# Graph network layer: normalised node updates, edge messages and sorted segment sums

A Trainium2 kernel in raw Bass, and a series of changes to it. Each change is traced through the code, then its result is given.

Each engine has its own program in one block, and explicit semaphores order them. After the edge tables are built, a net phase works in groups of four quads: SP loads scalars into `n_sct`, PE multiplies in `net_mm`, ACT fills `n_hid` in `net_silu`, and SP stores the result to `hid_tab`. Phase 1 then interleaves dense tiles of 1024 rows with edge quads of four 128-edge tiles, in a `step` function on every engine, and later phases finish the node and edge sums. Most working buffers come in twos or fours, and a writer waits on the semaphore count that shows the last reader of its buffer to be done. The `At` class turns a loop position into those counts, such as `u.times(2, 2)`.

## The inputs

The reference program's inputs, by name, type and shape:

~~~text
x: float32 [100000, 160]
src: int32 [25000]
dst: int32 [25000]
edge_attr_4: float32 [25000, 4]
edge_attr_8: float32 [25000, 8]
node_vec1: float32 [100000, 1]
L0_gnn_sc_w0: float32 [64, 64]
L0_gnn_sc_w1: float32 [32, 32]
L0_gnn_lin1_w0: float32 [64, 64]
L0_gnn_lin1_w1: float32 [32, 32]
L0_gnn_fc_w1: float32 [8, 64]
L0_gnn_fc_w2: float32 [64, 192]
L0_gnn_lin2_w0: float32 [96, 64]
L0_gnn_lin2_w1: float32 [96, 32]
L0_gnn_lin3_w: float32 [96, 1]
L1_gnn_W1: float32 [64, 64]
L1_gnn_W2: float32 [32, 64]
L1_gnn_W3: float32 [64, 32]
L1_gnn_W4: float32 [32, 32]
L1_gnn_W5: float32 [32, 32]
L1_gnn_Ws: float32 [64, 64]
L1_gnn_Wv: float32 [32, 32]
~~~

## The kernel

This version passes the check below. Parts that the changes do not touch are left out, as marked.

~~~python
from contextlib import ExitStack
import concourse.bass as bass
from concourse import mybir
P = 128
GD = 8
GQ = 4
D = 160
DS, DU, DV = 64, 32, 96
XW = D + 1
EW = 6
SW = 8
CW = D + 1
EPS = 1e-5
FAR = 1 << 20
W_SC, W_L1, W_FC1, W_FC2, W_R1, W_R2, W_R3 = 0, 416, 832, 1088, 1472, 1569, 1730
W_W1T, W_W2T, W_W3T, W_W4T, W_W5T = 1795, 1859, 1955, 2019, 2115
W_WS, W_WVK, W_WV, W_WVA, W_WVB, W_END = 2211, 2275, 2371, 2403, 2499, 2595
U_C, U_A, U_D, U_B = 0, 32, 97, 193
U_SEG = 2 * P
class At:
    def __init__(self, i, c, period=4):
        self.i, self.c, self.period = i + c // period, c % period, period
    def __add__(self, n):
        return At(self.i, self.c + n, self.period)
    def __sub__(self, n):
        return At(self.i, self.c - n, self.period)
    def times(self, m, plus=0):
        return self.i * (self.period * m) + (self.c * m + plus)
    def over(self, k, m=1, plus=0):
        return self.i * (self.period // k * m) + (self.c // k * m + plus)
    def mod(self, k):
        return self.c % k
    def within(self, count):
        return not isinstance(self.i, int) or 0 <= self.i * self.period + self.c < count
def wait(eng, sem, value):
    if not (isinstance(value, int) and value <= 0):
        eng.wait_ge(sem, value)
def gnn_kernel(nc, xa, src, dst, dst_rows, number, edges_in, scalars_in, scalars_t_in, wpack, out):
    f32, i32 = mybir.dt.float32, mybir.dt.int32
    ALU, ACT, AX = mybir.AluOpType, mybir.ActivationFunctionType, mybir.AxisListType
    N = xa.shape[0]
    T = src.shape[1]
    Q = T // GQ
    UROWS = P * GD
    U = -(-N // UROWS)
    assert U == 2 * Q and Q % 4 == 1 and Q >= 13
    TA = min(T, P)
    def scratch(name, shape, dt=f32):
        return nc.dram_tensor(name, shape, dt).ap()
# ... lines 50 to 60 left out
    CH = GQ * P
# ... lines 62 to 66 left out
    NU = U - 1
# ... lines 68 to 73 left out
    with ExitStack() as ctx:
        def sb(name, shape, dt=f32):
            return ctx.enter_context(nc.sbuf_tensor(name, shape, dt))
        def two(name, shape, dt=f32):
            return [sb(f"{name}{i}", shape, dt) for i in range(2)]
        def four(name, shape, dt=f32):
            return [sb(f"{name}{i}", shape, dt) for i in range(4)]
        def sem(name):
            return ctx.enter_context(nc.semaphore(name))
        def sem2(name):
            return [sem(f"{name}{i}") for i in range(2)]
        bank = [ctx.enter_context(nc.psum_tensor(f"bank{i}", [P, 512], f32)) for i in range(8)]
# ... lines 86 to 107 left out
        k_ed = sb("k_ed", [P, GQ, EW])
        k_sc = sb("k_sc", [P, GQ, SW])
        k_row = sb("k_row", [P, CH], i32)
        k_rnum = sb("k_rnum", [P, CH])
        k_less = sb("k_less", [P, GQ])
        k_rank = sb("k_rank", [P, GQ])
        k_tile = sb("k_tile", [P, GQ])
        k_pos = sb("k_pos", [P, GQ])
        k_put = sb("k_put", [P, GQ], i32)
        x_all = sb("x_all", [P, 4 * GD * XW])
        x_in = [x_all[:, i * GD * XW:(i + 1) * GD * XW] for i in range(4)]
        k_cmp = x_all[:, 2 * GD * XW:2 * GD * XW + GQ * CH].rearrange("p (c f) -> p c f", c=GQ)
        eps = sb("eps", [P, 1])
        minus_half = sb("minus_half", [P, GQ])
        st1, st2 = four("st1", [P, GD, 3]), two("st2", [P, GD, 3])
        sd1, sd2 = four("sd1", [P, GD]), two("sd2", [P, GD])
        inv1, inv2 = four("inv1", [P, GD]), two("inv2", [P, GD])
        scl1, nmr2 = four("scl1", [P, GD]), two("nmr2", [P, GD])
        hb = two("hb", [P, GD * P])
        hr = two("hr", [P, GD * 32])
        hT = two("hT", [P, 512])
        hR = two("hR", [P, P])
        x1 = two("x1", [P, GD * D])
        h1 = two("h1", [P, GD * D])
        yo = two("yo", [P, GD * D])
        i_src = two("i_src", [P, GQ], i32)
        i_dst = four("i_dst", [P, GQ], i32)
        scly = two("scly", [P, 3 * GQ])
        i_put = two("i_put", [P, GQ], i32)
# ... lines 137 to 140 left out
        carry = two("carry", [P, GQ * P])
        x_e = two("x_e", [P, GQ * XW])
        h_e = sb("h_e", [P, GQ * P])
        hr_e = sb("hr_e", [P, GQ * 32])
        part2 = two("part2", [P, GQ * D])
        eT = two("eT", [P, 512])
        eR = two("eR", [P, P])
        g_e = two("g_e", [P, D + DV])
        feat = two("feat", [P, 512])
        fT = two("fT", [P, 512])
        xr = two("xr", [P, CW])
        v_e = two("v_e", [P, CW])
        tot = two("tot", [P, GQ * CW])
        n_sct = [t[0:GQ * SW, 0:CH] for t in yo]
        n_hid = [t[:, 0:GQ * 2 * P] for t in x1]
        x_q = [x_all[:, i * GQ * XW:(i + 1) * GQ * XW] for i in range(4)]
        cv = [c[:, :] for c in two("cv", [P, GQ * CW])] + [hb[i][:, 0:GQ * CW] for i in range(2)]
        trig = [two(f"trig{n}", [P, 2 * GQ]) for n in range(8)]
        st_e = two("st_e", [P, GQ, 3])
        sd_e = two("sd_e", [P, GQ])
        inv_e = two("inv_e", [P, GQ])
        scl_e = two("scl_e", [P, GQ])
        s_w = sem("weights_loaded")
        s_tab_in = sem("edge_tables_loaded")
        s_fill = sem("table_edges_filled")
        s_id = sem("identity_built")
# ... lines 167 to 181 left out
        s_rows = sem("edge_rows_copied")
        k_own = sem("sort_keys_loaded")
        k_chunk = sem("sort_chunk_loaded")
        k_z = sem("sort_count_cleared")
        k_step = sem("sort_count_steps")
        k_ps = sem("sort_place_steps")
        k_sct = sem("sort_rows_scattered")
        k_sct2 = sem("sorted_scalars_transposed")
        k_go = sem("sort_quad_may_start")
        k_tab = sem("sorted_tables_loaded")
        n_row = 64 if T > P else 32
        block = ctx.enter_context(nc.Block())
        n_in = sem2("net_scalars_loaded")
        n_mm = sem("net_products_done")
        n_act = sem("net_hidden_ready")
        n_st = sem2("net_hidden_stored")
        d_in = [sem(f"x_loaded{i}") for i in range(4)]
        d_ln1 = sem("dense_moments1")
        d_sq1 = sem("dense_root1_ready")
        d_cen = sem("dense_centred")
        d_tr = sem("dense_h_transposed")
        d_hT = sem("dense_hT_copied")
        d_mm = sem("dense_product_done")
        d_scl = sem("dense_scale_ready")
        d_nmr = sem("dense_norm2_ready")
        d_x1 = sem("dense_x1_ready")
# ... lines 208 to 274 left out
        m_z = sem("p3_first_carry_cleared")
        def x3(t, w, g):
            return t[:, :].rearrange("p (g f) -> p g f", g=g, f=w)
        def stat(st, n, k):
            return st[:, 0:n, k]
        def ed(par, t, a, b):
            return q_ed[par][:, t * EW + a:t * EW + b]
        def bc_mid(ap, n):
            return ap.unsqueeze(1).to_broadcast([P, n, ap.shape[1]])
        def bc_last(ap, n):
            return ap.unsqueeze(2).to_broadcast([P, ap.shape[1], n])
        @block.sync
        def _(sp):
# ... lines 288 to 291 left out
            sp.dma_start(t_src[:, :], src).then_inc(s_src_in, 16)
            sp.dma_start(wp[:, :], wpack).then_inc(s_w, 16)
            sp.wait_ge(s_fill, 2)
            def load_rows(rows, signal):
# ... lines 296 to 301 left out
            for u in range(2):
                sp.dma_start(x_in[u], x_u[u]).then_inc(d_in[u], 16)
            sp.dma_start(edges.rearrange("p t f -> p (t f)"), edges_in.rearrange("p t f -> p (t f)")).then_inc(s_rows, 16)
            sp.dma_start(scalars_t.rearrange("q f p -> (q f) p"), scalars_t_in.rearrange("q f p -> (q f) p")).then_inc(s_rows, 16)
# ... lines 306 to 329 left out
                                 dst_sorted.rearrange("p (q c) -> q c p", c=GQ)[a],
                                 allow_slow_non_contiguous=True).then_inc(k_sct2, 16)
                    for t in range(GQ):
                        sp.dma_start(scalars_t.rearrange("q (c f) p -> q c f p", c=GQ)[a, t],
                                     scalars_sorted.rearrange("p (q c) f -> q c f p", c=GQ)[a, t],
                                     allow_slow_non_contiguous=True).then_inc(k_sct2, 16)
                sp.wait_ge(k_sct2, 16 * (T + Q))
                load_rows(row_tab, k_tab)
            sp.wait_ge(s_rows, 48)
            NB = -(-Q // GQ)
            def net_load(g):
                n = min(GQ, Q - g * GQ)
                wait(sp, n_mm, 2 * (g - 1))
                sp.dma_start(n_sct[g % 2][:, 0:n * P].rearrange("f (q p) -> f q p", p=P),
                             scalars_t[g * GQ:g * GQ + n].rearrange("q f p -> f q p")).then_inc(n_in[g % 2], 16)
            def net_store(g):
                n = min(GQ, Q - g * GQ)
                sp.wait_ge(n_act, 2 * g + 2)
                sp.dma_start(hid_tab[g * GQ:g * GQ + n].rearrange("q p f -> p q f"),
                             n_hid[g % 2][:, 0:n * 2 * P].rearrange("p (q f) -> p q f", f=2 * P)).then_inc(n_st[g % 2], 16)
            net_load(0)
            net_load(1)
            sp.wait_ge(s_car, 1)
            sp.dma_start(carry_tab[0:TA, :], c_row[0][0:TA, :]).then_inc(s_car_out, 16)
            if T > P:
                sp.dma_start(carry_tab[P:T, :], c_row[1][0:T - P, :]).then_inc(s_car_out, 16)
            for g in range(NB):
                net_store(g)
                if g + 2 < NB:
                    net_load(g + 2)
            for j in range(2):
                sp.wait_ge(n_st[j], 16 * ((NB + 1 - j) // 2))
            sp.wait_ge(s_car_out, n_row // 2)
            sp.wait_ge(s_cz, 1)
            def x_load(u, last=False):
                wait(sp, d_x1, u.times(4, -12))
                sp.dma_start(x_in[u.mod(4)], x_l if last else x_u[u.times(1)]).then_inc(d_in[u.mod(4)], 16)
            def dense_store(u, last=False):
                j = u.mod(2)
                if last:
                    sp.wait_ge(d_sth[1 - j], 16 * (U // 2))
                    sp.wait_ge(d_sto[1 - j], 16 * (U // 2))
                sp.wait_ge(d_h1, u.times(2, 2))
                sp.dma_start(h_l if last else h_u[u.times(1)], h1[j][:, :]).then_inc(d_sth[j], 16)
                sp.wait_ge(d_y, u.times(2, 2))
                sp.dma_start(o_l if last else o_u[u.times(1)], yo[j][:, :]).then_inc(d_sto[j], 16)
            def p1_hidden(q):
                j = q.mod(2)
                wait(sp, e_pw, q.times(GQ, -GQ))
                sp.dma_start(q_hid[j][:, :], hid_tab[q.times(1)]).then_inc(e_hid[j], 16)
            def p1_tables(q):
                j = q.mod(2)
                wait(sp, e_v, q.times(GQ, -GQ))
                sp.dma_start(q_ed[j][:, :], ed_q[q.times(1)]).then_inc(e_tb[j], 16)
                sp.dma_start(q_row[j][:, :], row_q[q.times(1)].partition_broadcast(P)).then_inc(e_tb[j], 16)
            def p1_carry(q):
                j = q.mod(2)
                wait(sp, e_seg, q.times(GQ, -GQ))
                sp.dma_start(carry[j][P - 1:P, :], carry_q[q.times(1)].unsqueeze(0)).then_inc(e_ca[j], 16)
            def p1_store(q):
                sp.wait_ge(e_tot, q.times(GQ, GQ))
                sp.dma_start(sum_tab[q.times(1)], tot[q.mod(2)][:, :]).then_inc(e_st[q.mod(2)], 16)
            def step(v, last=False, laststore=False):
                q = At(v.i, v.c // 2, 2)
                if v.within(U) and (v - 2).within(U):
                    x_load(v, last)
                if v.mod(2) == 0 and q.within(Q):
                    p1_tables(q)
                if v.mod(2) == 1 and q.within(Q):
                    p1_carry(q)
                    p1_hidden(q)
                if (v - 4).within(U):
                    dense_store(v - 4, laststore)
                if v.mod(2) == 1 and (q - 2).within(Q):
                    p1_store(q - 2)
# ... lines 405 to 414 left out
            def p2_sums(q):
                wait(sp, r_x1, q.times(2, -6))
                sp.dma_start(cv[q.mod(4)], sum_tab[q.times(1)]).then_inc(r_cv[q.mod(4)], 16)
            def p2_store(q):
                sp.wait_ge(r_y, q.times(1, 1))
                sp.dma_start(y_tab[q.times(1)], yo[q.mod(2)][:, 0:GQ * D]).then_inc(r_sty[q.mod(2)], 16)
            def p2_step(v):
                if (v - 1).within(Q):
                    p2_sums(v - 1)
                if (v - 6).within(Q):
                    p2_store(v - 6)
# ... lines 426 to 439 left out
            def p3_y(q):
                j = q.mod(2)
                wait(sp, m_o, q.times(GQ, -GQ))
                sp.dma_start(x1[j][:, 0:GQ * D], y_tab[q.times(1)]).then_inc(m_y[j], 16)
# ... lines 444 to 459 left out
        def _(pool):
            nc.gpsimd.memset(t_next[:, :], N + 5).then_inc(s_fill, 1)
            nc.gpsimd.memset(t_last[0][:, :], -1)
            nc.gpsimd.memset(t_last[1][:, :], -1).then_inc(s_fill, 1)
            nc.gpsimd.memset(eps[:, :], EPS)
            nc.gpsimd.memset(minus_half[:, :], -0.5)
            nc.gpsimd.memset(ones[:, :], 1.0).then_inc(s_ones, 1)
            pool.wait_ge(s_ones, 1)
            nc.gpsimd.memset(ident[:, :], 0.0).then_inc(s_id, 1)
            pool.wait_ge(s_id, 1)
            nc.gpsimd.affine_select(out=ident[:, :], in_=ident[:, :], compare_op=ALU.not_equal, fill=1.0, base=0,
                                    pattern=[[-1, P]], channel_multiplier=1).then_inc(s_id, 1)
            def gather(rows, into, width, index, signal):
                pool.sem_inc(s_turn, 1)
                for t in range(GQ):
                    nc.gpsimd.indirect_dma_start(
                        into[:, t * width:(t + 1) * width], None, rows,
                        bass.IndirectOffsetOnAxis(ap=index[:, t:t + 1], axis=0)).then_inc(signal, 16)
            def scatter_tile(rows, tile, index, t, signal):
                pool.sem_inc(s_turn, 1)
                nc.gpsimd.indirect_dma_start(
                    rows, bass.IndirectOffsetOnAxis(ap=index[:, t:t + 1], axis=0), tile, None,
                    bounds_check=N - 1, oob_is_err=False).then_inc(signal, 16)
# ... lines 483 to 499 left out
            for j in range(2):
                nc.gpsimd.memset(carry[j][:, :], 0.0)
            nc.gpsimd.memset(tot[1][:, :], 0.0).then_inc(s_cz, 1)
            def index_copy(into, table, q, signal):
                nc.gpsimd.tensor_copy(into[:, :], table[:, bass.ds(q.times(GQ), GQ)]).then_inc(signal, 1)
                pool.wait_ge(signal, q.times(1, 1))
            def p1_gather(q):
                j = q.mod(2)
                wait(pool, e_g[j], q.over(2, 64))
                index_copy(i_src[j], t_src, q, e_ix)
                wait(pool, e_cen, q.times(1, -1))
                wait(pool, e_scl, q.times(4, -4))
                gather(xa, x_e[j], XW, i_src[j], e_g[j])
            def dense_y(u):
                j = u.mod(2)
                for h in range(2):
                    pool.wait_ge(d_h1, u.times(2, h + 1))
                    if h == 0:
                        wait(pool, d_sto[j], u.over(2, 16))
                    a, b = h * GQ * D, (h + 1) * GQ * D
                    nc.gpsimd.tensor_tensor(yo[j][:, a:b], x1[j][:, a:b], h1[j][:, a:b], ALU.add).then_inc(d_y, 1)
            def dense_scale(u):
                j = u.mod(4)
                pool.wait_ge(d_scl, u.times(2, 1))
                nc.gpsimd.tensor_tensor(scl1[j][:, :], inv1[j][:, :], x3(x_in[j], XW, GD)[:, :, D], ALU.mult).then_inc(d_scl, 1)
            def centre(into, rest, rows, st, g, signal):
                x = x3(rows, XW, g)
                nc.gpsimd.tensor_tensor(x3(into, P, g), x[:, :, 32:D], bc_last(stat(st, g, 1), P), ALU.subtract)
                nc.gpsimd.tensor_tensor(x3(rest, 32, g), x[:, :, 0:32], bc_last(stat(st, g, 1), 32),
                                        ALU.subtract).then_inc(signal, 1)
            def p1_centre(q):
                pool.wait_ge(e_ln, q.times(1, 1))
                wait(pool, e_tr, q.times(1))
                centre(h_e, hr_e, x_e[q.mod(2)], st_e[q.mod(2)], GQ, e_cen)
            def p1_scale(q):
                j = q.mod(2)
                nc.gpsimd.tensor_scalar(sd_e[j][:, :], stat(st_e[j], GQ, 2), 1.0 / D, EPS, ALU.mult, ALU.add).then_inc(e_scl, 1)
                pool.wait_ge(e_scl, q.times(4, 1))
                nc.gpsimd.tensor_tensor(inv_e[j][:, :], sd_e[j][:, :], minus_half[:, :], ALU.pow).then_inc(e_scl, 1)
                wait(pool, e_gg, q.times(GQ, -GQ))
                pool.wait_ge(e_scl, q.times(4, 2))
                nc.gpsimd.tensor_tensor(scl_e[j][:, :], inv_e[j][:, :], x3(x_e[j], XW, GQ)[:, :, D], ALU.mult).then_inc(e_scl, 1)
                pool.wait_ge(e_scl, q.times(4, 3))
                pool.wait_ge(e_tb[j], q.over(2, 32, 32))
                nc.gpsimd.tensor_tensor(scly[j][:, :].rearrange("p (t i) -> p t i", i=3), bc_last(scl_e[j][:, :], 3),
                                        x3(q_ed[j], EW, GQ)[:, :, 1:4], ALU.mult).then_inc(e_scl, 1)
            def step(w):
                q = At(w.i, w.c // 2, 2)
                if (w - 1).within(U):
                    dense_scale(w - 1)
                if w.mod(2) == 0 and (q + 1).within(Q):
                    p1_gather(q + 1)
                if (w - 3).within(U):
                    dense_y(w - 3)
                if w.mod(2) == 1 and (q + 1).within(Q):
                    p1_centre(q + 1)
                    p1_scale(q + 1)
            pool.wait_ge(s_src_in, 16)
            p1_gather(At(0, 0, 2))
            p1_centre(At(0, 0, 2))
            p1_scale(At(0, 0, 2))
            for w in range(4):
# ... lines 562 to 567 left out
            def p2_gather(q):
                k = q.mod(4)
                wait(pool, r_g[k], q.over(4, 64))
                index_copy(i_dst[k], t_gat, q, r_ix)
                wait(pool, r_x1, q.times(2, -6))
                gather(xa, x_q[k], XW, i_dst[k], r_g[k])
            def p2_scatter(q):
                j = q.mod(2)
                wait(pool, r_put[j], q.over(2, 64))
                index_copy(i_put[j], t_put, q, r_px)
                pool.wait_ge(r_h1, q.times(1, 1))
                for t in range(GQ):
                    scatter_tile(h1_all, h1[j][:, t * D:(t + 1) * D], i_put[j], t, r_put[j])
            def p2_step(w):
                if w.within(Q):
                    p2_gather(w)
                if (w - 4).within(Q):
                    p2_scatter(w - 4)
# ... lines 586 to 600 left out
            def p3_gather(n):
                j, t = n.c // GQ % 2, n.mod(4)
                if t == 0:
                    wait(pool, m_g[j], n.over(8, 64))
                    index_copy(i_src[j], t_src, At(n.i, n.c // GQ, 2), m_ix)
                wait(pool, m_ft, n.times(1, -7))
                wait(pool, m_ss, n.times(1, -7))
                pool.sem_inc(s_turn, 1)
                nc.gpsimd.indirect_dma_start(
                    h1[j][:, t * D:(t + 1) * D], None, h1_all,
                    bass.IndirectOffsetOnAxis(ap=i_src[j][:, t:t + 1], axis=0)).then_inc(m_g[j], 16)
            def p3_scatter(n):
                j, t = n.c // GQ % 2, n.mod(4)
                if t == 0:
                    wait(pool, m_put[j], n.over(8, 64))
                    index_copy(i_put[j], t_put, At(n.i, n.c // GQ, 2), m_px)
                pool.wait_ge(m_o, n.times(1, 1))
# ... lines 618 to 633 left out
        def _(act):
            def dense_h1(u, h):
                j = u.mod(2)
                act.wait_ge(d_nmr, u.times(2, 2))
                wait(act, d_y, u.times(2, h - 3))
                wait(act, d_sth[j], u.over(2, 16))
                for k in range(h * GQ, (h + 1) * GQ):
                    ins = nc.scalar.activation(h1[j][:, k * D:(k + 1) * D], x1[j][:, k * D:(k + 1) * D], ACT.Relu,
                                               bias=nmr2[j][:, k:k + 1], scale=inv2[j][:, k:k + 1])
                ins.then_inc(d_h1, 1)
            def root(into, st, n, signal):
                nc.scalar.activation(into[:, 0:n], stat(st, n, 2), ACT.Sqrt, bias=eps[:, :],
                                     scale=1.0 / D).then_inc(signal, 1)
            def dense_root1(u):
                act.wait_ge(d_ln1, u.times(1, 1))
                wait(act, d_scl, u.times(2, -7))
                root(sd1[u.mod(4)], st1[u.mod(4)], GD, d_sq1)
            def dense_root2(u):
                act.wait_ge(d_ln2, u.times(1, 1))
                wait(act, d_nmr, u.times(2, -3))
                root(sd2[u.mod(2)], st2[u.mod(2)], GD, d_sq2)
            def dense_copy(u, h):
                act.wait_ge(d_tr, u.times(2, h + 1))
                wait(act, d_mm, u.times(4, 2 * h - 2))
                nc.scalar.activation(hT[h][:, :], bank[0][:, :], ACT.Relu)
                nc.scalar.activation(hR[h][:, :], bank[1][:, 0:P], ACT.Relu).then_inc(d_hT, 1)
            def net_silu(g):
                n = min(GQ, Q - g * GQ)
                for h in range(2):
                    act.wait_ge(n_mm, 2 * g + h + 1)
                    wait(act, n_st[g % 2], 16 * (g // 2))
                    nc.scalar.activation(
# ... lines 666 to 668 left out
            def p1_copy(q):
                act.wait_ge(e_tr, q.times(1, 1))
                wait(act, e_pw, q.times(GQ, -GQ))
                nc.scalar.activation(eT[q.mod(2)][:, :], bank[4][:, :], ACT.Relu)
                nc.scalar.activation(eR[q.mod(2)][:, :], bank[1][:, P:2 * P], ACT.Relu).then_inc(e_hT, 1)
            def p1_rest(n):
                act.wait_ge(e_u, n.times(1, 1))
                wait(act, e_v, n.times(1, -1))
                nc.scalar.activation(xr[n.mod(2)][:, 0:65], bank[7][:, U_B:U_B + 65], ACT.Copy).then_inc(e_xb, 1)
            def p1_source(n):
                act.wait_ge(e_pw, n.times(1, 1))
                j, t = n.c // GQ % 2, n.mod(4)
                act.wait_ge(e_scl, n.over(4, 4, 4))
                wait(act, e_ft, n.times(1, -1))
                g, b = g_e[n.mod(2)], bank[5 + n.mod(2)]
# ... lines 684 to 688 left out
            def p1_total(n):
                act.wait_ge(e_seg, n.times(1, 1))
                j, t = n.c // GQ % 2, n.mod(4)
                if t == 0:
                    wait(act, e_st[j], n.over(8, 16))
                nc.scalar.activation(tot[j][:, t * CW:(t + 1) * CW], bank[1][:, U_SEG:U_SEG + CW],
                                     ACT.Copy).then_inc(e_tot, 1)
            def p1_feat_t(n):
                act.wait_ge(e_ftr, n.times(1, 1))
                wait(act, e_u, n.times(1, -1))
                nc.scalar.activation(fT[n.mod(2)][:, 0:384], bank[4][:, 0:384], ACT.Copy).then_inc(e_fte, 1)
# ... lines 700 to 709 left out
            def step(u):
                q = At(u.i, u.c // 2, 2)
                odd = u.mod(2) == 1
                if (u - 2).within(U):
                    dense_root2(u - 2)
                if u.within(U):
                    dense_root1(u)
                slot(u, 0)
                if u.within(U):
                    dense_copy(u, 0)
                if (u - 2).within(U):
                    dense_h1(u - 2, 0)
                if odd and (q + 1).within(Q):
                    p1_copy(q + 1)
                slot(u, 1)
                if u.within(U):
                    dense_copy(u, 1)
                if (u - 2).within(U):
                    dense_h1(u - 2, 1)
# ... lines 729 to 738 left out
            def p2_h1(q):
                j = q.mod(2)
                act.wait_ge(r_nmr, q.times(2, 2))
                wait(act, r_y, q.times(1, -1))
                wait(act, r_put[j], q.over(2, 64))
                for t in range(GQ):
                    ins = nc.scalar.activation(h1[j][:, t * D:(t + 1) * D], x1[j][:, t * D:(t + 1) * D], ACT.Relu,
                                               bias=nmr2[j][:, t:t + 1], scale=inv2[j][:, t:t + 1])
                ins.then_inc(r_h1, 1)
            def p2_copy(q):
                act.wait_ge(r_tr, q.times(1, 1))
                wait(act, r_mm, q.times(1))
                nc.scalar.activation(eT[0][:, :], bank[0][:, :], ACT.Relu)
                nc.scalar.activation(eR[0][:, :], bank[1][:, 0:P], ACT.Relu).then_inc(r_hT, 1)
            def p2_sines(q):
                j = q.mod(2)
                act.wait_ge(r_ang, q.times(8, 8))
                nc.scalar.activation(trig[4][j][:, :], trig[3][j][:, :], ACT.Sin).then_inc(r_sin, 1)
            def p2_root1(q):
                j = q.mod(2)
                act.wait_ge(r_ln1, q.times(1, 1))
                wait(act, r_scl, q.times(4, -7))
                root(sd_e[j], st_e[j], GQ, r_sq1)
# ... lines 762 to 783 left out
            def p3_scalars(n):
                j, t = n.c // GQ % 2, n.mod(4)
                if t == 0:
                    act.wait_ge(m_g[j], n.over(8, 64, 64))
                wait(act, m_ftr, n.times(1, -1))
                nc.scalar.activation(feat[n.mod(2)][:, 448:512], h1[j][:, t * D:t * D + DS], ACT.Copy).then_inc(m_ss, 1)
            def p3_total(n):
                j, t = n.c // GQ % 2, n.mod(4)
                act.wait_ge(m_seg, n.times(1, 1))
                nc.scalar.activation(tot[j][:, t * CW:t * CW + D], bank[4 + n.mod(2)][:, 0:D], ACT.Copy).then_inc(m_tot, 1)
            def p3_feat_t(n):
                act.wait_ge(m_ftr, n.times(1, 1))
                wait(act, m_u, n.times(1, -1))
                nc.scalar.activation(fT[n.mod(2)][:, :], bank[n.mod(2)][:, :], ACT.Copy).then_inc(m_fte, 1)
# ... lines 798 to 813 left out
        def _(pe):
            def transpose_rows(main, rest, ps_main, ps_rest, tr_sem):
                for t in range(GQ):
                    nc.tensor.transpose(ps_main[:, t * P:(t + 1) * P], main[:, t * P:(t + 1) * P], ident[:, :])
                nc.tensor.transpose(ps_rest, rest, ident[:, :]).then_inc(tr_sem, 1)
            def linear(dst_ps, main, rest, w, t):
                nc.tensor.matmul(dst_ps, main[:, t * P:(t + 1) * P], wp[:, w:w + D], start=True, stop=False)
                return nc.tensor.matmul(dst_ps[:, 0:DS], rest[:, :], wp[:, w + D + t * DS:w + D + (t + 1) * DS],
                                        start=False, stop=True)
# ... lines 823 to 844 left out
                    if k % 2 == 1:
                        ins.then_inc(d_mm, 1)
            def dense_tr(u, h):
                pe.wait_ge(d_cen, u.times(1, 1))
                wait(pe, d_hT, u.times(2, h))
                wait(pe, e_tot, u.times(2, h - 2))
                q = At(u.i, u.c // 2, 2) + u.c % 2 * h
                pe.wait_ge(e_hT, q.times(1, 1) if q.within(Q) else Q)
                transpose_rows(hb[u.mod(2)][:, h * 4 * P:(h + 1) * 4 * P], hr[u.mod(2)][:, h * P:(h + 1) * P], bank[0],
                               bank[1][:, 0:P], d_tr)
            def net_mm(g):
                n = min(GQ, Q - g * GQ)
                pe.wait_ge(n_in[g % 2], 16 * (g // 2) + 16)
                for h in range(2):
                    wait(pe, n_act, 2 * (g - 2) + h + 1)
                    nc.tensor.matmul(bank[2 * (g % 2) + h][:, 0:n * P],
                                     wp[0:32, W_FC1 + h * P:W_FC1 + (h + 1) * P], n_sct[g % 2][:, 0:n * P],
                                     start=True, stop=True).then_inc(n_mm, 1)
            def p1_tr(q):
                pe.wait_ge(e_cen, q.times(1, 1))
                wait(pe, e_fte, q.times(GQ, -2))
                wait(pe, d_hT, q.times(4, -1))
                wait(pe, e_tot, q.times(4, -4))
                transpose_rows(h_e[:, :], hr_e[:, :], bank[4], bank[1][:, P:2 * P], e_tr)
            def p1_parts(n):
                pe.wait_ge(e_fte, n.times(1, 1))
                wait(pe, e_v, n.times(1))
                f = fT[n.mod(2)]
                nc.tensor.matmul(bank[7][:, U_C:U_C + 97], f[:, 0:P], wp[:, W_R1:W_R1 + 97], start=True, stop=True)
                nc.tensor.matmul(bank[7][:, U_D:U_D + 161], f[:, P:2 * P], wp[:, W_R2:W_R2 + 161],
                                 start=True, stop=False)
                nc.tensor.matmul(bank[7][:, U_B:U_B + 65], f[:, 2 * P:3 * P], wp[:, W_R3:W_R3 + 65],
                                 start=False, stop=True).then_inc(e_u, 1)
            def p1_source(n):
                j, t = n.c // GQ % 2, n.mod(4)
                if t == 0:
                    pe.wait_ge(e_hT, n.over(4, 1, 1))
                    pe.wait_ge(e_hid[j], n.over(8, 16, 16))
                wait(pe, e_ft, n.times(1, -1))
                b = bank[5 + n.mod(2)]
# ... lines 885 to 888 left out
            def p1_sum(n, dense_copied):
                j, t = n.c // GQ % 2, n.mod(4)
                if t == 0:
                    pe.wait_ge(e_sc, n.over(4, 1, 1))
                    pe.wait_ge(e_ca[j], n.over(8, 16, 16))
                pe.wait_ge(e_v, n.times(1, 1))
                wait(pe, e_tot, n.times(1))
# ... lines 896 to 901 left out
            def p1_feat_t(n):
                pe.wait_ge(e_ft, n.times(1, 1))
                wait(pe, e_fte, n.times(1))
                if n.mod(4) == 2 and (n + 2).within(T):
                    pe.wait_ge(e_hT, (n + 2).over(4, 1, 1))
                f = feat[n.mod(2)]
                for c, at in enumerate((0, 128, 192)):
# ... lines 909 to 925 left out
            def step(u):
                slot(u, 0)
                if u.within(U):
                    dense_tr(u, 0)
                slot(u, 1)
                if u.within(U):
                    dense_tr(u, 1)
# ... lines 933 to 983 left out
            def p3_sum(n):
                j, t = n.c // GQ % 2, n.mod(4)
                if t == 0:
                    pe.wait_ge(m_sc, n.over(4, 1, 1))
                pe.wait_ge(m_v, n.times(1, 1))
                wait(pe, m_tot, n.times(1))
# ... lines 990 to 1008 left out
        def _(v):
            V = nc.vector
            def paired_stats(st, pair, rows, width):
                two_rows = rows[:, 2 * pair * width:(2 * pair + 2) * width].rearrange("p (g f) -> p f g", f=width)
                return V.bn_stats(st[:, 2 * pair:2 * pair + 2, :].rearrange("p g k -> p (g k)"), two_rows[:, 0:D, :])
            def shift_of(nmr, st, inv, n, signal):
                V.scalar_tensor_tensor(nmr[:, 0:n], stat(st, n, 1), -1.0, inv[:, 0:n], ALU.mult, ALU.mult).then_inc(signal, 1)
# ... lines 1016 to 1028 left out
                        def counted(ins, n):
                            ins.then_inc(k_step, 1)
                            v.wait_ge(k_step, a * (Q * 6) + b * 6 + (n + 1))
# ... lines 1032 to 1040 left out
                    def placed(ins, n):
                        ins.then_inc(k_ps, 1)
                        v.wait_ge(k_ps, a * 7 + n)
# ... lines 1044 to 1059 left out
            V.tensor_scalar(t_gat[:, :], f_dst[:, :], float(N - 1), None, ALU.min)
            V.tensor_tensor(f_put[:, :], f_dst[:, :], f_next[:, :], ALU.is_equal).then_inc(s_tabc, 1)
            v.wait_ge(s_tabc, 2)
            V.scalar_tensor_tensor(f_next[:, :], f_put[:, :], float(FAR), f_dst[:, :], ALU.mult, ALU.add) \
# ... lines 1064 to 1073 left out
            v.wait_ge(s_mp, 16)
            def piece(r, cols, into, at, factor):
                w = 32 * (r % 4)
                return V.tensor_scalar(into[w:w + 32, at:at + cols], bank[4 + r // 4][w:w + 32, 0:cols], factor, None, ALU.mult)
# ... lines 1078 to 1100 left out
            FS = 0.25 * float(DV) ** -0.5
# ... lines 1102 to 1109 left out
            def dense_stats(u):
                j = u.mod(4)
                v.wait_ge(d_in[j], u.over(4, 16, 16))
                for pair in range(GD // 2):
                    ins = paired_stats(st1[j], pair, x_in[j], XW)
                ins.then_inc(d_ln1, 1)
            def dense_centre(u):
                j, x = u.mod(2), x3(x_in[u.mod(4)], XW, GD)
                v.wait_ge(d_ln1, u.times(1, 1))
                wait(v, d_tr, u.times(2, -2))
                V.tensor_tensor(x3(hb[j], P, GD), x[:, :, 32:D], bc_last(stat(st1[u.mod(4)], GD, 1), P), ALU.subtract)
                V.tensor_tensor(x3(hr[j], 32, GD), x[:, :, 0:32], bc_last(stat(st1[u.mod(4)], GD, 1), 32),
                                ALU.subtract).then_inc(d_cen, 1)
            def dense_inverse(u):
                j = u.mod(4)
                v.wait_ge(d_sq1, u.times(1, 1))
                V.reciprocal(inv1[j][:, :], sd1[j][:, :]).then_inc(d_scl, 1)
            def dense_x1(u, pair):
                j, h = u.mod(2), pair // 2
                if pair == 0:
                    v.wait_ge(d_scl, u.times(2, 2))
                if pair % 2 == 0:
                    wait(v, d_y, u.times(2, h - 3))
                v.wait_ge(d_mm, u.times(4, pair + 1))
                for k in (2 * pair, 2 * pair + 1):
                    ins = V.scalar_tensor_tensor(x1[j][:, k * D:(k + 1) * D], bank[2 + pair % 2][:, k % 2 * D:(k % 2 + 1) * D],
                                                 scl1[u.mod(4)][:, k:k + 1], x_in[u.mod(4)][:, k * XW:k * XW + D],
                                                 ALU.mult, ALU.add)
                ins.then_inc(d_x1, 1)
            def dense_stats2(u, pair):
                j = u.mod(2)
                v.wait_ge(d_x1, u.times(4, pair + 1))
                ins = paired_stats(st2[j], pair, x1[j], D)
                if pair == 3:
                    ins.then_inc(d_ln2, 1)
            def dense_inverse2(u):
                j = u.mod(2)
                v.wait_ge(d_sq2, u.times(1, 1))
                wait(v, d_h1, u.times(2, -2))
                V.reciprocal(inv2[j][:, :], sd2[j][:, :]).then_inc(d_nmr, 1)
            def dense_shift2(u):
                j = u.mod(2)
                v.wait_ge(d_nmr, u.times(2, 1))
                shift_of(nmr2[j], st2[j], inv2[j], GD, d_nmr)
            def selector(q):
                j = q.mod(2)
                key = f_dst[:, bass.ds(q.times(GQ), GQ)]
                return V.tensor_tensor(x3(same[j], P, GQ), x3(q_row[j], P, GQ), bc_last(key, P), ALU.is_equal)
            def p1_stats(q):
                j = q.mod(2)
                v.wait_ge(e_g[j], q.over(2, 64, 64))
                for pair in range(GQ // 2):
                    ins = paired_stats(st_e[j], pair, x_e[j], XW)
                ins.then_inc(e_ln, 1)
            def p1_selectors(q):
                wait(v, e_seg, q.times(GQ, -GQ))
                v.wait_ge(e_tb[q.mod(2)], q.over(2, 32, 32))
                selector(q).then_inc(e_sc, 1)
            def p1_outer(n):
# ... lines 1169 to 1190 left out
            def step(u):
                s0, s1 = At(u.i, 2 * u.c, 8), At(u.i, 2 * u.c + 1, 8)
                q1 = At(u.i, u.c // 2, 2) + 1
                now, ahead, tile = (u - 1).within(U), (u + 1).within(U), s0.within(T)
                rows = u.mod(2) == 0 and q1.within(Q)
                odd = u.mod(2) == 1 and q1.within(Q)
                if now:
                    dense_x1(u - 1, 0)
                if (u - 2).within(U):
                    dense_inverse2(u - 2)
                if now:
                    dense_x1(u - 1, 1)
                if (u - 2).within(U):
                    dense_shift2(u - 2)
                if now:
                    dense_stats2(u - 1, 0)
                    dense_stats2(u - 1, 1)
                if (s0 - 2).within(T):
                    p1_outer(s0 - 2)
                if tile:
                    p1_features(s0, 0)
                    p1_features(s0, 1)
                if (s0 - 2).within(T):
                    p1_message(s0 - 2)
                if ahead:
                    dense_stats(u + 1)
                if now:
                    dense_x1(u - 1, 2)
                if u.within(U):
                    dense_inverse(u)
                if now:
                    dense_x1(u - 1, 3)
                if ahead:
                    dense_centre(u + 1)
                if now:
                    dense_stats2(u - 1, 2)
                    dense_stats2(u - 1, 3)
                if rows:
                    p1_stats(q1)
                if (s1 - 2).within(T):
                    p1_outer(s1 - 2)
                if tile:
                    p1_features(s1, 0)
                    p1_features(s1, 1)
                if (s1 - 2).within(T):
                    p1_message(s1 - 2)
                if odd:
                    p1_selectors(q1)
# ... lines 1239 to 1252 left out
            CA = 6.28125
            CB = 0.0019350051879882812
            CC = PI2 - CA - CB
            ROUND = 1.5 * 2.0 ** 23
            PI_IN = 3.1415925
            def p2_stats(q):
                j = q.mod(2)
                v.wait_ge(r_g[q.mod(4)], q.over(4, 64, 64))
                for pair in range(GQ // 2):
                    ins = paired_stats(st_e[j], pair, x_q[q.mod(4)], XW)
# ... lines 1263 to 1271 left out
            def p2_angle(q, part):
# ... lines 1273 to 1275 left out
                if part == 0:
                    v.wait_ge(r_cv[q.mod(4)], q.over(4, 16, 16))
                    ins = V.tensor_tensor(ang[:, 0:GQ], x3(cv[q.mod(4)], CW, GQ)[:, :, 0], x3(x_q[q.mod(4)], XW, GQ)[:, :, D],
                                          ALU.mult)
# ... lines 1280 to 1338 left out
            def p2_norm2(q, part):
                j = q.mod(2)
                if part == 0:
                    v.wait_ge(r_sq2, q.times(1, 1))
                    V.reciprocal(inv2[j][:, 0:GQ], sd2[j][:, 0:GQ]).then_inc(r_nmr, 1)
                else:
                    v.wait_ge(r_nmr, q.times(2, 1))
                    shift_of(nmr2[j], st2[j], inv2[j], GQ, r_nmr)
            def p2_y(q):
                j = q.mod(2)
                v.wait_ge(r_h1, q.times(1, 1))
                wait(v, r_sty[j], q.over(2, 16))
                V.tensor_tensor(yo[j][:, 0:GQ * D], x1[j][:, 0:GQ * D], h1[j][:, 0:GQ * D], ALU.add).then_inc(r_y, 1)
            def p2_step(q):
                a, b, c = q.within(Q), (q - 1).within(Q), (q - 2).within(Q)
# ... lines 1354 to 1406 left out
            def p3_features(n):
                j, t = n.c // 4 % 2, n.mod(4)
                if t == 0:
                    v.wait_ge(m_g[j], n.over(8, 64, 64))
                wait(v, m_ftr, n.times(1, -1))
                f, h = feat[n.mod(2)], h1[j][:, t * D:(t + 1) * D]
# ... lines 1413 to 1429 left out
            def p3_out(n):
                j, t = n.c // GQ % 2, n.mod(4)
                if t == 0:
                    v.wait_ge(m_y[j], n.over(8, 16, 16))
                    wait(v, m_put[j], n.over(8, 64))
                v.wait_ge(m_tot, n.times(1, 1))
                V.scalar_tensor_tensor(yo[j][:, t * D:(t + 1) * D], tot[j][:, t * CW:t * CW + D], 0.0,
                                       x1[j][:, t * D:(t + 1) * D], ALU.max, ALU.add).then_inc(m_o, 1)
            def p3_same(n):
                j = n.c // GQ % 2
                wait(v, m_seg, n.times(1, -GQ))
                v.wait_ge(m_tb[j], n.over(8, 48, 48))
                selector(At(n.i, n.c // GQ, 2)).then_inc(m_sc, 1)
            def p3_slot(n):
# ... lines 1444 to 1467 left out
    def kron(a, shift=0):
        k = np.zeros((DV, DV), np.float32)
        for i in range(3):
            k[np.ix_(u3 + i, u3 + (i + shift) % 3)] = a
        return k
# ... lines 1473 to 1500 left out
def kernel(**inputs):
# ... lines 1502 to 1505 left out
    N, E = w["x"].shape[0], w["src"].shape[0]
    T = -(-E // (P * GQ)) * GQ
    pad = T * P - E
    def by_tile(a, fill):
        a = np.concatenate([a, np.full((pad,) + a.shape[1:], fill, a.dtype)])
        return np.ascontiguousarray(np.swapaxes(a.reshape((T, P) + a.shape[1:]), 0, 1))
# ... lines 1512 to 1524 left out
    aps = {k: nc.dram_tensor(f"in_{k}", a.shape, mybir.dt.from_np(a.dtype), kind="ExternalInput").ap()
           for k, a in arrays.items()}
    out = nc.dram_tensor("out", (N, D), mybir.dt.float32, kind="ExternalOutput").ap()
# ... lines 1528 to 1531 left out
~~~

## The check

Each version is built for the chip and then run in the instruction-level simulator with its race detector on. The run must end, and the outputs must be finite and agree with the reference within bounds. A version can fail by a data race (a PSUM bank conflict among them), a semaphore race, a deadlock, NaN or inf, wrong values, a read of memory that it has not written, or a refusal by the build. The simulator fills memory that was never written with NaN and refuses most reads of bytes that still belong to an earlier tile.

## Change 1, to the kernel above

~~~diff
--- before.py
+++ after.py
@@ -355,8 +355,8 @@
                 sp.dma_start(carry_tab[P:T, :], c_row[1][0:T - P, :]).then_inc(s_car_out, 16)
             for g in range(NB):
                 net_store(g)
-                if g + 2 < NB:
-                    net_load(g + 2)
+                if g + 4 < NB:
+                    net_load(g + 4)
             for j in range(2):
                 sp.wait_ge(n_st[j], 16 * ((NB + 1 - j) // 2))
             sp.wait_ge(s_car_out, n_row // 2)
~~~

The SP loop that follows each net_store(g) now issues net_load(g + 4), guarded by g + 4 < NB, in place of net_load(g + 2), while the two loads before the loop stay as they were. Two things are to be checked: whether n_in[g % 2] reaches the count that net_mm(g) awaits for every g below NB, and whether the n_mm wait inside each net_load can be met where SP issues it.

`net_load(0)` and `net_load(1)` stand before the loop, and the loop's first load is `net_load(4)`, so groups 2 and 3 are given no load. `n_in[0]` takes 16 from group 0 and its next 16 from group 4. `net_mm(2)` awaits `16 * (g // 2) + 16`, which is 32, so it depends on `net_load(4)`. Past that wait it would take group 4's scalars for its own, a second fault that the wait hides.

`net_load(4)` begins with `wait(sp, n_mm, 2 * (g - 1))`, a count of 6. Each `net_mm` adds 2, so groups 0 and 1 bring `n_mm` to 4, and the next two increments belong to `net_mm(2)`. `net_store(0)` needs only `n_act` at 2, so SP passes it and stops at the load.

PE waits for `n_in[0]` at 32 with 16 there; SP, holding the missing DMA, waits for `n_mm` at 6 with 4 there. `net_silu(2)` needs 5 and stops too. With `NB` at its minimum of 4, the guard admits no load and `net_mm(2)` starves likewise.

Verdict: it deadlocks.

Result: the version deadlocked.

~~~text
DeadlockException: Deadlock detected!
simulate(): machine quiescent with 8 timeline(s) still parked — deadlock:
  Core 0: PE waits for SP, SP waits for PE.
  The program has branches, so an instruction said to be still to come may never run.
  Core 0: PE is stuck at I-3123 (EventSemaphore, just before kernel.py:860): net_scalars_loaded0 (Sem129) is 16 and must be >= 32. SP I-205 (DMACopy, kernel.py:343) would add 16, but SP is stuck at it; 4 more instructions would add to it.
  Core 0: SP is stuck at I-205 (DMACopy, kernel.py:343): net_products_done (Sem131) is 4 and must be >= 6. PE I-3124 (Matmult, kernel.py:860) would add 1, but comes 1 instruction after I-3123, where PE is stuck; 21 more instructions would add to it.
[cut]
~~~

## Change 2, to the kernel above

~~~diff
--- before.py
+++ after.py
@@ -151,7 +151,7 @@
         xr = two("xr", [P, CW])
         v_e = two("v_e", [P, CW])
         tot = two("tot", [P, GQ * CW])
-        n_sct = [t[0:GQ * SW, 0:CH] for t in yo]
+        n_sct = [yo[i % 2][0:GQ * SW, i // 2 * CH:(i // 2 + 1) * CH] for i in range(4)]
         n_hid = [t[:, 0:GQ * 2 * P] for t in x1]
         x_q = [x_all[:, i * GQ * XW:(i + 1) * GQ * XW] for i in range(4)]
         cv = [c[:, :] for c in two("cv", [P, GQ * CW])] + [hb[i][:, 0:GQ * CW] for i in range(2)]
@@ -191,7 +191,7 @@
         k_tab = sem("sorted_tables_loaded")
         n_row = 64 if T > P else 32
         block = ctx.enter_context(nc.Block())
-        n_in = sem2("net_scalars_loaded")
+        n_in = [sem(f"net_scalars_loaded{i}") for i in range(4)]
         n_mm = sem("net_products_done")
         n_act = sem("net_hidden_ready")
         n_st = sem2("net_hidden_stored")
@@ -339,24 +339,24 @@
             NB = -(-Q // GQ)
             def net_load(g):
                 n = min(GQ, Q - g * GQ)
-                wait(sp, n_mm, 2 * (g - 1))
-                sp.dma_start(n_sct[g % 2][:, 0:n * P].rearrange("f (q p) -> f q p", p=P),
-                             scalars_t[g * GQ:g * GQ + n].rearrange("q f p -> f q p")).then_inc(n_in[g % 2], 16)
+                wait(sp, n_mm, 2 * (g - 3))
+                sp.dma_start(n_sct[g % 4][:, 0:n * P].rearrange("f (q p) -> f q p", p=P),
+                             scalars_t[g * GQ:g * GQ + n].rearrange("q f p -> f q p")).then_inc(n_in[g % 4], 16)
             def net_store(g):
                 n = min(GQ, Q - g * GQ)
                 sp.wait_ge(n_act, 2 * g + 2)
                 sp.dma_start(hid_tab[g * GQ:g * GQ + n].rearrange("q p f -> p q f"),
                              n_hid[g % 2][:, 0:n * 2 * P].rearrange("p (q f) -> p q f", f=2 * P)).then_inc(n_st[g % 2], 16)
-            net_load(0)
-            net_load(1)
+            for g in range(4):
+                net_load(g)
             sp.wait_ge(s_car, 1)
             sp.dma_start(carry_tab[0:TA, :], c_row[0][0:TA, :]).then_inc(s_car_out, 16)
             if T > P:
                 sp.dma_start(carry_tab[P:T, :], c_row[1][0:T - P, :]).then_inc(s_car_out, 16)
             for g in range(NB):
                 net_store(g)
-                if g + 2 < NB:
-                    net_load(g + 2)
+                if g + 4 < NB:
+                    net_load(g + 4)
             for j in range(2):
                 sp.wait_ge(n_st[j], 16 * ((NB + 1 - j) // 2))
             sp.wait_ge(s_car_out, n_row // 2)
@@ -545,8 +545,6 @@
                                         x3(q_ed[j], EW, GQ)[:, :, 1:4], ALU.mult).then_inc(e_scl, 1)
             def step(w):
                 q = At(w.i, w.c // 2, 2)
-                if (w - 1).within(U):
-                    dense_scale(w - 1)
                 if w.mod(2) == 0 and (q + 1).within(Q):
                     p1_gather(q + 1)
                 if (w - 3).within(U):
@@ -858,7 +856,7 @@
                 for h in range(2):
                     wait(pe, n_act, 2 * (g - 2) + h + 1)
                     nc.tensor.matmul(bank[2 * (g % 2) + h][:, 0:n * P],
-                                     wp[0:32, W_FC1 + h * P:W_FC1 + (h + 1) * P], n_sct[g % 2][:, 0:n * P],
+                                     wp[0:32, W_FC1 + h * P:W_FC1 + (h + 1) * P], n_sct[g % 4][:, 0:n * P],
                                      start=True, stop=True).then_inc(n_mm, 1)
             def p1_tr(q):
                 pe.wait_ge(e_cen, q.times(1, 1))
~~~

The scalar loads of the net phase go from two buffers and semaphores to four, with n_sct cut from column ranges of yo, and the Pool step drops its dense_scale(w - 1) call. Two things are to be checked: whether net_mm(g) waits on the n_in semaphore and count that net_load(g) raises, and whether d_scl still reaches u.times(2, 2) for dense_x1 with scl1 written.

`net_load(g)` now raises `n_in[g % 4]`, while `net_mm` keeps `pe.wait_ge(n_in[g % 2], 16 * (g // 2) + 16)`. So `n_in[0]` is raised by loads 0, 4 and 8 and awaited by groups 0, 2 and 4 at 16, 32 and 48. Load 4, issued after `net_store(0)`, releases `net_mm(2)`, and load 5 releases `net_mm(3)`. `net_mm(4)` needs load 8, which stands after `net_store(4)`.

Four groups leave `n_mm` and `n_act` at 8. SP's `net_store(4)` waits for `n_act` at 10, ACT's `net_silu(4)` for `n_mm` at 9, and PE, which owes that product, for `n_in[0]` at 48 with 32 there. The circle is closed. With only four groups, load 4 is not issued and `net_mm(2)` already starves.

`d_scl` gets one increment from `dense_inverse` and lost its other with the `dense_scale` call, which also wrote `scl1`: a second fault. That call stood in Pool's `step`, behind `p1_scale(At(0, 0, 2))`, whose `e_tb[0]` wait needs `p1_tables`, issued by SP after the net loop.

Verdict: it deadlocks.

Result: the version deadlocked.

~~~text
DeadlockException: Deadlock detected!
simulate(): machine quiescent with 8 timeline(s) still parked — deadlock:
  Core 0: SP waits for ACT, ACT waits for PE, PE waits for SP.
  The program has branches, so an instruction said to be still to come may never run.
  Core 0: SP is stuck at I-221 (DMACopy, kernel.py:348): net_hidden_ready (Sem134) is 8 and must be >= 10. ACT I-1913 (Activation, kernel.py:663) would add 1, but comes 1 instruction after I-1912, where ACT is stuck; 17 more instructions would add to it.
  Core 0: ACT is stuck at I-1912 (EventSemaphore, just before kernel.py:663): net_products_done (Sem133) is 8 and must be >= 9. PE I-3114 (Matmult, kernel.py:858) would add 1, but comes 1 instruction after I-3113, where PE is stuck; 17 more instructions would add to it.
[cut]
~~~

## Change 3, to the kernel above

~~~diff
--- before.py
+++ after.py
@@ -151,7 +151,7 @@
         xr = two("xr", [P, CW])
         v_e = two("v_e", [P, CW])
         tot = two("tot", [P, GQ * CW])
-        n_sct = [t[0:GQ * SW, 0:CH] for t in yo]
+        n_sct = [yo[i % 2][0:GQ * SW, i // 2 * CH:(i // 2 + 1) * CH] for i in range(4)]
         n_hid = [t[:, 0:GQ * 2 * P] for t in x1]
         x_q = [x_all[:, i * GQ * XW:(i + 1) * GQ * XW] for i in range(4)]
         cv = [c[:, :] for c in two("cv", [P, GQ * CW])] + [hb[i][:, 0:GQ * CW] for i in range(2)]
@@ -191,7 +191,7 @@
         k_tab = sem("sorted_tables_loaded")
         n_row = 64 if T > P else 32
         block = ctx.enter_context(nc.Block())
-        n_in = sem2("net_scalars_loaded")
+        n_in = [sem(f"net_scalars_loaded{i}") for i in range(4)]
         n_mm = sem("net_products_done")
         n_act = sem("net_hidden_ready")
         n_st = sem2("net_hidden_stored")
@@ -339,24 +339,24 @@
             NB = -(-Q // GQ)
             def net_load(g):
                 n = min(GQ, Q - g * GQ)
-                wait(sp, n_mm, 2 * (g - 1))
-                sp.dma_start(n_sct[g % 2][:, 0:n * P].rearrange("f (q p) -> f q p", p=P),
-                             scalars_t[g * GQ:g * GQ + n].rearrange("q f p -> f q p")).then_inc(n_in[g % 2], 16)
+                wait(sp, n_mm, 2 * (g - 3))
+                sp.dma_start(n_sct[g % 4][:, 0:n * P].rearrange("f (q p) -> f q p", p=P),
+                             scalars_t[g * GQ:g * GQ + n].rearrange("q f p -> f q p")).then_inc(n_in[g % 4], 16)
             def net_store(g):
                 n = min(GQ, Q - g * GQ)
                 sp.wait_ge(n_act, 2 * g + 2)
                 sp.dma_start(hid_tab[g * GQ:g * GQ + n].rearrange("q p f -> p q f"),
                              n_hid[g % 2][:, 0:n * 2 * P].rearrange("p (q f) -> p q f", f=2 * P)).then_inc(n_st[g % 2], 16)
-            net_load(0)
-            net_load(1)
+            for g in range(4):
+                net_load(g)
             sp.wait_ge(s_car, 1)
             sp.dma_start(carry_tab[0:TA, :], c_row[0][0:TA, :]).then_inc(s_car_out, 16)
             if T > P:
                 sp.dma_start(carry_tab[P:T, :], c_row[1][0:T - P, :]).then_inc(s_car_out, 16)
             for g in range(NB):
                 net_store(g)
-                if g + 2 < NB:
-                    net_load(g + 2)
+                if g + 4 < NB:
+                    net_load(g + 4)
             for j in range(2):
                 sp.wait_ge(n_st[j], 16 * ((NB + 1 - j) // 2))
             sp.wait_ge(s_car_out, n_row // 2)
@@ -854,11 +854,11 @@
                                bank[1][:, 0:P], d_tr)
             def net_mm(g):
                 n = min(GQ, Q - g * GQ)
-                pe.wait_ge(n_in[g % 2], 16 * (g // 2) + 16)
+                pe.wait_ge(n_in[g % 4], 16 * (g // 4) + 16)
                 for h in range(2):
                     wait(pe, n_act, 2 * (g - 2) + h + 1)
                     nc.tensor.matmul(bank[2 * (g % 2) + h][:, 0:n * P],
-                                     wp[0:32, W_FC1 + h * P:W_FC1 + (h + 1) * P], n_sct[g % 2][:, 0:n * P],
+                                     wp[0:32, W_FC1 + h * P:W_FC1 + (h + 1) * P], n_sct[g % 4][:, 0:n * P],
                                      start=True, stop=True).then_inc(n_mm, 1)
             def p1_tr(q):
                 pe.wait_ge(e_cen, q.times(1, 1))
~~~

The scalar loads of the net phase go from two buffers and semaphores to four, with n_sct cut from column ranges of yo, and loads are issued four groups ahead. Two things are to be checked: whether net_load(g)'s wait for n_mm at 2 * (g - 3) covers the last read of n_sct[g % 4], and whether net_mm(g)'s wait on n_in[g % 4] matches exactly the loads into that buffer.

The four `n_sct` blocks are columns 0:512 and 512:1024 of `yo[0]` and `yo[1]`, disjoint within rows of 1280, and no printed line uses `yo` for anything else before phase 1. The last reader of group g's block is `net_mm(g - 4)`. Each `net_mm` raises `n_mm` twice, so that read is over at `2 * (g - 4) + 2`, equal to the awaited `2 * (g - 3)`; matmuls complete in program order, as the Trainium skill's TensorE page states. For g below 4 the value is not positive and `wait` emits nothing.

Load g is number `g // 4 + 1` on `n_in[g % 4]`, so `16 * (g // 4) + 16` is its full count. Load g + 4 is held until `net_mm(g)` is done, which keeps one load in flight per semaphore. Four loads before the loop and `g + 4` inside it cover every group, since `Q >= 13` gives `NB >= 4`.

`net_load(g + 4)` follows `net_store(g)` and needs only group g's products, so no wait points forward. Pool's later `dense_y` writes to `yo` come behind `p1_scale`'s `e_tb` wait, raised after SP's final `n_st` waits.

Verdict: it passes the check.

Result: the version passed the check.
